# A change to a kernel

A Trainium2 kernel in raw Bass. Each change is traced through the code before it is run; then its result is given, and at the end why.

## The inputs

The reference program's inputs, by name, type and shape:

~~~text
x: float32 [16, 256, 256]
ctx_1024: float32 [16, 256, 256]
mask_Bx1x1xS2_ik0: int32 [16, 1, 1, 256]
L0_xattn_Wq: float32 [256, 256]
L0_xattn_bq: float32 [256]
L0_xattn_Wk: float32 [256, 256]
L0_xattn_bk: float32 [256]
L0_xattn_Wv: float32 [256, 256]
L0_xattn_bv: float32 [256]
L0_xattn_Wo: float32 [256, 256]
L0_xattn_bo: float32 [256]
L0_ffn_wg: float32 [256, 8]
L0_ffn_W: float32 [8, 256, 256]
L0_ffn_b: float32 [8, 256]
~~~

## The kernel

This version passes the check below. Parts that the changes do not touch are left out, as marked.

~~~python
from contextlib import ExitStack
import concourse.bass as bass
from concourse import mybir
P = 128
ALU = mybir.AluOpType
ACT = mybir.ActivationFunctionType
AX = mybir.AxisListType
F32 = mybir.dt.float32
BF16 = mybir.dt.bfloat16
I32 = mybir.dt.int32
U32 = mybir.dt.uint32
RING = 3
EPS = 1e-5
NEG = -1e9
FAR = 1e6
PAIRS = [(0, 0), (0, 1), (1, 0), (0, 2), (2, 0), (1, 1)]
def xattn_moe(nc, x, ctx_in, mask, wq, bq, wk, bk, wv, bv, wo, bo, wg, w_exp, b_exp, out):
    B, S, D = x.shape
    E = wg.shape[1]
    T = B * S
    CAP = T // E
    H = 16
    DEP = D // H
    KC = D // P
    TC = S // P
    HH = H // 2
    QUADS = 2 * H // 4
    TERM = len(PAIRS) * DEP
    MROW = TERM
    XROW = TERM + 3
    KROWS = XROW + 3
    SCALE = float(DEP) ** -0.5
# ... lines 33 to 38 stand in the diff
    m_v = mask.rearrange("b o u (c p) -> b (o u p) c", p=P)
    out_v = out.rearrange("b (c p) d -> b p c d", p=P)
    out_rows = out.rearrange("b s d -> (b s) d")
    split_d = nc.dram_tensor("split_d", (RING, 2, 3, H * DEP, S), BF16, kind="Internal").ap()
    maskp_d = nc.dram_tensor("maskp_d", (B, 3, S), BF16, kind="Internal").ap()
    negmax_d = nc.dram_tensor("negmax_d", (RING, 6, H, S), BF16, kind="Internal").ap()
    slots_d = nc.dram_tensor("slots_d", (T, ROW), F32, kind="Internal").ap()
    with ExitStack() as es:
        def sb(name, shape, dt=F32):
            return es.enter_context(nc.sbuf_tensor(name, shape, dt))
        def sem(name):
            return es.enter_context(nc.semaphore(name))
        w_sb = {n: sb(f"w{n}", [P, KC, D]) for n in "qkvo"}
        wg_sb = sb("wg_sb", [P, KC, E])
        bias_qk = sb("bias_qk", [P, 2, KC])
        bv_sb = sb("bv_sb", [P, D])
        bo_sb = sb("bo_sb", [P, D])
        ident = sb("ident", [P, P])
        tri = sb("tri", [P, P], BF16)
# ... lines 58 to 66 stand in the diff
        x_sb = sb("x_sb", [P, RING, TC, D])
        c_sb = sb("c_sb", [P, RING, TC, D])
        st1 = sb("st1", [P, TC, 6])
# ... lines 70 to 74 left out
        qk = sb("qk", [P, 2, KC, S])
        parts = sb("parts", [P, 2, 3, KC, S], BF16)
        qs = sb("qs", [P, RING, H, S], BF16)
        ks = sb("ks", [P, RING, H, S], BF16)
# ... lines 79 to 84 stand in the diff
        probs = sb("probs", [P, 4, 2 * S])
        av = sb("av", [P, 2, 2, S])
        rec = sb("rec", [P, 2, TC, HH])
# ... lines 88 to 105 left out
        loc = sb("loc", [P, TC, E])
        locv = sb("locv", [P, TC])
        slotf = sb("slotf", [P, TC])
# ... lines 109 to 126 stand in the diff
        x_landed = [sem(f"x_landed{s}") for s in range(RING)]
        c_landed = [sem(f"c_landed{s}") for s in range(RING)]
        mc_landed = [sem(f"mc_landed{s}") for s in range(RING)]
        xr_landed = [sem(f"xr_landed{s}") for s in range(RING)]
        split_out = [sem(f"split_out{s}") for s in range(RING)]
        stack_landed = [sem(f"stack_landed{s}") for s in range(RING)]
        nm_out = [sem(f"nm_out{h}") for h in range(2)]
# ... lines 134 to 141 stand in the diff
        TASKS = ["MTb", "CT", "C2T", "XT", "NT", "K", "O", "Q", "MTa", "V", "X2T", "C1T", "R", "L"]
        made = {t: sem(f"made_{t}") for t in TASKS}
        took = {t: sem(f"took_{t}") for t in TASKS}
# ... lines 145 to 151 stand in the diff
        p2_ready = sem("p2_ready")
        exp_done = sem("exp_done")
        pv_done = sem("pv_done")
        av_ready = [sem("av_ready0"), sem("av_ready1")]
        mbias_ready = sem("mbias_ready")
# ... lines 157 to 159 left out
        rs2_chain = sem("rs2_chain")
# ... lines 161 to 165 left out
        we_T = sem("we_T")
        weT_ready = sem("weT_ready")
        gn_ready = sem("gn_ready")
        gT_made = sem("gT_made")
        gT_ready = sem("gT_ready")
        y_made = sem("y_made")
        y_chain = sem("y_chain")
        gtok_ready = sem("gtok_ready")
        ROUTE1, ROUTE2 = 11, 6
        ROUTE = ROUTE1 + ROUTE2
# ... lines 176 to 183 stand in the diff
            return True if known is None else 0 <= known + stage < B
        def wait(eng, s, value):
            if isinstance(value, int) and value <= 0:
                return
            eng.wait_ge(s, value)
        def apart(eng):
            eng.sem_inc(passed, 1)
        def claim(pe, task, i, known):
            order = [t for t in TASKS if bank_of(t) is bank_of(task)]
            n = order.index(task)
            back = 0
            while True:
                n -= 1
                if n < 0:
                    n, back = len(order) - 1, back + 1
# ... lines 199 to 204 stand in the diff
        def slot_of(slot, stage):
            return (slot + stage) % RING
        block = es.enter_context(nc.Block())
        def looped(eng, turn):
            for i in range(-3, FULL[0]):
                turn(i, i, i % RING, lambda st, i=i: (i + st) // RING + 1)
            with eng.Fori(0, len(FULL) // RING) as j:
                for u in range(RING):
                    c = u + FULL[0]
                    turn(j * RING + c, None, c % RING, lambda st, c=c: j + ((c + st) // RING + 1))
            for i in range(FULL[-1] + 1, B + 1):
# ... lines 216 to 243 stand in the diff
                    sp.dma_start(x_sb[:, s], x_v[i + 3]).then_inc(x_landed[s], 16)
                    wait(sp, made["CT"], i + 1)
                    apart(sp)
# ... lines 247 to 260 stand in the diff
                    apart(sp)
                    wait(sp, p2_ready, H * i)
                    apart(sp)
                    for side, stack in ((0, qs), (1, ks)):
                        src = split_d[s, side].rearrange("r (h d) t -> r d h t", d=DEP)
                        for n, pair in enumerate(PAIRS):
                            sp.dma_start(stack[n * DEP:(n + 1) * DEP, s], src[pair[side]]).then_inc(stack_landed[s], 16)
# ... lines 268 to 292 stand in the diff
                    apart(sp)
                    sp.dma_start(out_v[i - 1], rows[:, s, :, 0:D]).then_inc(store_out[s], 16)
# ... lines 295 to 325 stand in the diff
            pool.wait_ge(pool_const, 4)
            g.affine_select(out=ident[:, :], in_=ident[:, :], compare_op=ALU.not_equal, fill=1.0,
                            base=0, pattern=[[-1, P]], channel_multiplier=1).then_inc(pool_const, 1)
            g.affine_select(out=tri[:, :], in_=tri[:, :], compare_op=ALU.is_gt, fill=0.0,
                            base=0, pattern=[[1, P]], channel_multiplier=-1).then_inc(pool_const, 1)
            g.iota(iota8[:, :, :], pattern=[[0, TC], [1, E]], base=0, channel_multiplier=0,
                   allow_small_or_imprecise_dtypes=True).then_inc(pool_const, 1)
            g.iota(tokf[:, :], pattern=[[P, TC]], base=-S, channel_multiplier=1,
                   allow_small_or_imprecise_dtypes=True).then_inc(pool_const, 1)
# ... lines 335 to 354 stand in the diff
                    g.tensor_scalar(rs1[:, 0], mv1[:, :, 1], EPS, None, ALU.add).then_inc(rs1_chain, 1)
                    pool.wait_ge(rs1_chain, 2 * (i + 3) + 1)
                    apart(pool)
                    g.tensor_tensor(rs1[:, 1], rs1[:, 0], expo[:, :], ALU.pow).then_inc(rs1_chain, 1)
                if has(0, i, known):
# ... lines 360 to 368 stand in the diff
                                    ALU.add).then_inc(xr_ready, 1)
                    pool.wait_ge(ln2_chain, 4 * i)
                    apart(pool)
                    g.tensor_scalar(rs2[:, :], mv2[:, :, 1], EPS, None, ALU.add).then_inc(rs2_chain, 1)
                    pool.wait_ge(rs2_chain, 3 * (i - 1) + 1)
                    apart(pool)
# ... lines 375 to 401 stand in the diff
                        g.indirect_dma_start(slots_d, bass.IndirectOffsetOnAxis(ap=sloti[:, s, t:t + 1], axis=0),
# ... lines 403 to 440 stand in the diff
                        if k == 0:
                            act.wait_ge(mbias_ready, i + 1)
                        c = k % 2
# ... lines 444 to 455 left out
                    if k == 2 and has(3, i, known):
                        evac("XT", i + 3, xnT[:, :, :].rearrange("p c t -> p (c t)"))
                    if k == 2 and has(-1, i, known):
# ... lines 459 to 493 stand in the diff
            dve.wait_ge(mask_landed, 16)
            v.tensor_scalar(mask_f[:, :], mask_i[:, :], NEG / SCALE, None, ALU.mult).then_inc(dve_const, 1)
            dve.wait_ge(dve_const, 3)
            v.tensor_copy(mask_p[:, 0], mask_f[:, :]).then_inc(dve_const, 1)
# ... lines 498 to 502 left out
            v.tensor_tensor(mask_p[:, 2], mask_f[:, :], mask_p[:, 1], ALU.subtract).then_inc(dve_const, 1)
            dve.wait_ge(pool_const, 8)
            def normalise(task, half, b):
                src = bank_of(task)[:, :].rearrange("p (q h e) -> p q h e", q=TC, e=32)
# ... lines 507 to 517 stand in the diff
                for t in range(TC):
                    dve.wait_ge(chain, 4 * b + t + 1)
                    apart(dve)
                    v.bn_aggr(mv[:, t], st[:, t]).then_inc(chain, 1)
            def turn(i, known, slot, rnd):
                sp1 = slot_of(slot, -1)
                for k in range(QUADS):
                    if has(1, i, known):
                        for h in (2 * k, 2 * k + 1):
# ... lines 527 to 529 left out
                            if h == HH:
                                wait(dve, made["MTb"], i + 1)
                            v.tensor_reduce(mx[:, h], P1[h % 2][:, :].rearrange("p (q t) -> p q t", q=TC),
# ... lines 533 to 546 stand in the diff
                        dve.wait_ge(rs1_chain, 2 * (i + 4))
                        wait(dve, made["XT"], i + 3)
                        for t in range(TC):
                            r = v.tensor_scalar(xn[:, t], x_sb[:, slot_of(slot, 3), t], mv1[:, t, 0:1],
                                                rs1[:, 1, t:t + 1], ALU.subtract, ALU.mult)
                        r.then_inc(xn_ready, 1)
# ... lines 553 to 569 stand in the diff
                        r.then_inc(x2n_ready, 1)
                    if k == 5 and has(1, i, known):
# ... lines 572 to 579 stand in the diff
                                        ALU.add).then_inc(took["V"], 1)
                    if k == 5 and has(0, i, known):
                        normalise("C1T", 0, i)
                    if k == 6 and has(-1, i, known):
# ... lines 584 to 591 left out
                        v.tensor_copy(lg[:, :, :], bank_of("R")[:, 0:TC * E].rearrange("p (q e) -> p q e", e=E)
                                      ).then_inc(took["R"], 1)
                        dve.wait_ge(took["R"], i)
# ... lines 595 to 601 stand in the diff
                        for t in range(TC):
                            step(v.max_index(topi[:, t], top[:, t], lg[:, t]))
# ... lines 604 to 614 left out
                    if k == 7 and has(-1, i, known):
# ... lines 616 to 625 left out
                        v.tensor_tensor(loc[:, :, :], bank_of("L")[:, 0:TC * E].rearrange("p (q e) -> p q e", e=E),
                                        oh[:, :, :], ALU.mult).then_inc(took["L"], 1)
# ... lines 628 to 637 left out
                        step(v.tensor_tensor(slotf[:, :], slotf[:, :], late[:, :], ALU.add))
                        steps_done()
# ... lines 640 to 678 stand in the diff
            pe.wait_ge(pool_const, 8)
            pe.wait_ge(dve_const, 7)
# ... lines 681 to 705 left out
            def negmax(task, half, b, i, known):
                pe.wait_ge(max_done, H * b + HH * (half + 1))
                claim(pe, task, i, known)
                for q in range(TC):
                    r = t_.transpose(bank_of(task)[0:HH, q * P:(q + 1) * P], mx[:, half * HH:(half + 1) * HH, q], ident[:, :])
# ... lines 711 to 719 stand in the diff
                        if k == 0:
                            pe.wait_ge(nm_landed[0][slot], 16 * rnd(0))
# ... lines 722 to 799 left out
                    if k == 7 and has(-1, i, known):
                        pe.wait_ge(route, ROUTE * (i - 1) + ROUTE1)
                        claim(pe, "L", i, known)
                        o = bank_of("L")[:, 0:TC * E]
# ... lines 804 to 846 stand in the diff
    import numpy as _np
    import concourse.bacc as _bacc
# ... lines 849 to 861 left out
~~~

## The check

Each version is built for the chip and then run in the instruction-level simulator with its race detector on. The run must end, and the outputs must be finite and agree with the reference within bounds. A version can fail by a data race, a semaphore race, a deadlock, NaN or inf, wrong values, a read of memory that it has not written, or a refusal by the build. The simulator fills memory that was never written with NaN and refuses most reads of bytes that still belong to an earlier tile.

## Change 1, to the kernel above

~~~diff
--- before.py
+++ after.py
@@ -33,6 +33,9 @@
     ROW = D + 4
     MEAN, RSTD, GATE, TOK = D, D + 1, D + 2, D + 3
     GT = CAP // P
+    FARR = 4
+    FARS = T // (FARR * P)
+    GR = 6
     assert S == 256 and D == 256 and KC == 2 and TC == 2 and KROWS <= P
     x_v = x.rearrange("b (c p) d -> b p c d", p=P)
     c_v = ctx_in.rearrange("b (c p) d -> b p c d", p=P)
@@ -58,9 +61,7 @@
         onesm = sb("onesm", [P, P], BF16)
         expo = sb("expo", [P, TC])
         iota8 = sb("iota8", [P, TC, E])
-        far = sb("far", [P, 8 * ROW])
         ones_row = sb("ones_row", [3, H * S], BF16)
-        zero_row = sb("zero_row", [3, H * S], BF16)
         mask_i = sb("mask_i", [B, S], I32)
         mask_f = sb("mask_f", [B, S])
         mask_p = sb("mask_p", [B, 3, S], BF16)
@@ -79,6 +80,7 @@
         v_sb = sb("v_sb", [P, RING, TC, H, 32])
         mx = sb("mx", [P, H, TC])
         nm = sb("nm", [HH, 2, S])
+        zeros = sb("zeros", [P, KC * S])
         nmp = sb("nmp", [HH, 2, 3, S], BF16)
         mask_c = sb("mask_c", [P, RING, TC], I32)
         mbias = sb("mbias", [P, RING, TC])
@@ -109,18 +111,25 @@
         late = sb("late", [P, TC])
         tokf = sb("tokf", [P, TC])
         sloti = sb("sloti", [P, RING, TC], U32)
-        g_rows = sb("g_rows", [P, 2, GT, ROW])
-        w_in = sb("w_in", [P, 2, KC, D])
-        be_sb = sb("be_sb", [P, 2, D])
-        weT = sb("weT", [P, 2, KC, D])
-        g_n = sb("g_n", [P, GT, D])
-        g_T = sb("g_T", [P, 2, KC, S])
+        g_rows = sb("g_rows", [P, GR, GT, ROW])
+        g_flat = g_rows[:, :, :, :].rearrange("p e g r -> p (e g r)")
+        w_in = g_flat[:, 0:E * KC * D].rearrange("p (e c h) -> p e c h", e=E, c=KC)
+        far = g_flat[:, E * KC * D:E * KC * D + FARR * ROW]
+        zero_row = probs[0:3].rearrange("p s t -> p (s t)").bitcast(BF16)
+        be_sb = sb("be_sb", [P, E, D])
+        weT = sb("weT", [P, E, KC, D])
+        spare = [ks[:, s].rearrange("p h t -> p (h t)").bitcast(F32) for s in range(RING)]
+        g_n = spare[0].rearrange("p (s g n) -> p s g n", s=2, g=GT)
+        g_T = spare[1].rearrange("p (s r c t) -> p s r c t", s=2, r=2, c=KC)
+        g_out = spare[2].rearrange("p (s g n) -> p s g n", s=2, g=GT)
         g_y = sb("g_y", [P, 2, D])
-        g_out = sb("g_out", [P, 2, GT, D])
-        g_tok = sb("g_tok", [P, 2, GT], U32)
+        g_tok = sb("g_tok", [P, E, GT], U32)
         bank = [es.enter_context(nc.psum_tensor(f"bank{n}", [P, 512], F32)) for n in range(8)]
         P1, P2, CB, M = bank[0:2], bank[2:5], bank[5], bank[6:8]
+        wqk_landed = sem("wqk_landed")
         w_landed = sem("w_landed")
+        we_landed = sem("we_landed")
+        far_out = sem("far_out")
         mask_landed = sem("mask_landed")
         maskp_out = sem("maskp_out")
         const_out = sem("const_out")
@@ -134,8 +143,7 @@
         nm_landed = [[sem(f"nm_landed{h}_{s}") for s in range(RING)] for h in range(2)]
         store_out = [sem(f"store_out{s}") for s in range(RING)]
         scat_out = [sem(f"scat_out{s}") for s in range(RING)]
-        g_landed = [sem(f"g_landed{s}") for s in range(2)]
-        we_landed = [sem(f"we_landed{s}") for s in range(2)]
+        g_landed = [sem(f"g_landed{e}") for e in range(E)]
         y_out = [sem(f"y_out{s}") for s in range(2)]
         pool_const = sem("pool_const")
         dve_const = sem("dve_const")
@@ -145,7 +153,10 @@
         ln1_chain = sem("ln1_chain")
         rs1_chain = sem("rs1_chain")
         xn_ready = sem("xn_ready")
-        split_chain = sem("split_chain")
+        high_done = {t: sem(f"high_done_{t}") for t in "QK"}
+        mid_done = {t: sem(f"mid_done_{t}") for t in "QK"}
+        split_done = sem("split_done")
+        nm_high = [sem("nm_high0"), sem("nm_high1")]
         p1_ready = sem("p1_ready")
         max_done = sem("max_done")
         nm_chain = [sem("nm_chain0"), sem("nm_chain1")]
@@ -176,8 +187,11 @@
         STACK_DMAS = 2 * len(PAIRS) + 2
         STAGE = {"XT": 3, "CT": 3, "K": 3, "Q": 3, "V": 1, "MTa": 1, "MTb": 0, "C1T": 0,
                  "C2T": -1, "NT": -1, "O": -1, "X2T": -1, "R": -1, "L": -1}
+        WTURN = {-3: range(0, E // 2), -2: range(E // 2, E)}
         FULL = range(1, B - 3)
         assert len(FULL) % RING == 0
+        def g_bank(e, r):
+            return ((P2[0], P2[1]), (P2[2], CB))[e % 2][r]
         def bank_of(task):
             return M[TASKS.index(task) % 2]
         def has(stage, i, known):
@@ -199,6 +213,8 @@
                 if known is not None and known - back < -3:
                     return
                 t = order[n]
+                if known is None and back and STAGE[t] < 0:
+                    return
                 if has(STAGE[t], i, None if known is None else known - back):
                     wait(pe, took[t], i - back + STAGE[t] + 1)
                     return
@@ -216,28 +232,27 @@
                 turn(i, i, i % RING, lambda st, i=i: (i + st) // RING + 1)
         @block.sync
         def _(sp):
-            for n, w in zip("qkvo", (wq, wk, wv, wo)):
-                sp.dma_start(w_sb[n][:, :, :], w.rearrange("(c p) n -> p c n", p=P)).then_inc(w_landed, 16)
-            sp.dma_start(wg_sb[:, :, :], wg.rearrange("(c p) e -> p c e", p=P)).then_inc(w_landed, 16)
-            for n, v in enumerate((bq, bk)):
-                sp.dma_start(bias_qk[:, n, :], v.rearrange("(c p) -> p c", p=P),
-                             allow_slow_non_contiguous=True).then_inc(w_landed, 16)
-            for t, v in ((bv_sb, bv), (bo_sb, bo)):
-                sp.dma_start(t[:, :], v.rearrange("(o n) -> o n", o=1).to_broadcast([P, D])).then_inc(w_landed, 16)
-            sp.dma_start(mask_i[:, :], mask.rearrange("b o u s -> (b o u) s")).then_inc(mask_landed, 16)
-            sp.wait_ge(pool_const, 1)
-            far_v = slots_d.rearrange("(n p r) c -> n p (r c)", p=P, r=8)
-            for n in range(T // (8 * P)):
-                sp.dma_start(far_v[n], far[:, :]).then_inc(const_out, 16)
+            for b in range(RING):
+                sp.dma_start(x_sb[:, b], x_v[b]).then_inc(x_landed[b], 16)
+                sp.dma_start(c_sb[:, b], c_v[b]).then_inc(c_landed[b], 16)
             sp.wait_ge(dve_const, 2)
             for s in range(RING):
-                sp.dma_start(negmax_d[s, 0:3].rearrange("r h t -> r (h t)"), zero_row[:, :]).then_inc(const_out, 16)
+                sp.dma_start(negmax_d[s, 0:3].rearrange("r h t -> r (h t)"), zero_row).then_inc(const_out, 16)
                 sp.dma_start(ks[XROW:KROWS, s].rearrange("r h t -> r (h t)"), ones_row[:, :]).then_inc(const_out, 16)
             sp.wait_ge(dve_const, 7)
             sp.dma_start(maskp_d, mask_p[:, :, :]).then_inc(maskp_out, 16)
             sp.wait_ge(maskp_out, 16)
+            def negmax_rows(half, b, s, rnd_b):
+                hs = slice(half * HH, (half + 1) * HH)
+                wait(sp, nm_chain[half], 2 * (b + 1))
+                apart(sp)
+                sp.dma_start(negmax_d[s, 3:6, hs].rearrange("r h t -> h r t"), nmp[:, half]).then_inc(nm_out[half], 16)
+                wait(sp, nm_out[half], 16 * (b + 1))
+                apart(sp)
+                sp.dma_start(qs[MROW:KROWS, s, hs].rearrange("r h t -> r (h t)"),
+                             negmax_d[s, :, hs].rearrange("r h t -> r (h t)")).then_inc(nm_landed[half][s], 16)
             def turn(i, known, slot, rnd):
-                if has(3, i, known):
+                if has(3, i, known) and not (known is not None and known + 3 < RING):
                     s = slot_of(slot, 3)
                     wait(sp, xn_ready, i + 1)
                     apart(sp)
@@ -247,14 +262,24 @@
                     sp.dma_start(c_sb[:, s], c_v[i + 3]).then_inc(c_landed[s], 16)
                 if has(-1, i, known):
                     s = slot_of(slot, -1)
-                    wait(sp, took["O"], i - 1)
+                    wait(sp, max_done, H * i)
                     apart(sp)
                     sp.dma_start(xr[:, s], x_v[i - 1]).then_inc(xr_landed[s], 16)
                 if has(1, i, known):
                     s = slot_of(slot, 1)
-                    wait(sp, mbias_ready, i - 1)
+                    wait(sp, max_done, H * i)
                     apart(sp)
                     sp.dma_start(mask_c[:, s], m_v[i + 1], allow_slow_non_contiguous=True).then_inc(mc_landed[s], 16)
+                if has(2, i, known):
+                    s = slot_of(slot, 2)
+                    wait(sp, split_done, 2 * (i + 3))
+                    apart(sp)
+                    wait(sp, stack_landed[s], 16 * STACK_DMAS * (rnd(2) - 1))
+                    apart(sp)
+                    sp.dma_start(split_d[s].rearrange("e r (c p) t -> p (e r c) t", p=P),
+                                 parts[:, :, :, :, :].rearrange("p e r c t -> p (e r c) t")).then_inc(split_out[s], 16)
+                if has(0, i, known):
+                    negmax_rows(1, i, slot, rnd(0))
                 if has(2, i, known):
                     s = slot_of(slot, 2)
                     wait(sp, split_out[s], 16 * rnd(2))
@@ -268,25 +293,8 @@
                     sp.dma_start(qs[MROW:MROW + 3, s].rearrange("r h t -> r (h t)"), ones_row[:, :]).then_inc(stack_landed[s], 16)
                     sp.dma_start(ks[MROW:MROW + 3, s], maskp_d[i + 2].rearrange("r (o t) -> r o t", o=1).to_broadcast([3, H, S])
                                  ).then_inc(stack_landed[s], 16)
-                for half, stage in ((1, 0), (0, 1)):
-                    if has(stage, i, known):
-                        s = slot_of(slot, stage)
-                        hs = slice(half * HH, (half + 1) * HH)
-                        wait(sp, nm_chain[half], 4 * (i + stage + 1))
-                        apart(sp)
-                        sp.dma_start(negmax_d[s, 3:6, hs].rearrange("r h t -> h r t"), nmp[:, half]).then_inc(nm_out[half], 16)
-                        wait(sp, nm_out[half], 16 * (i + stage + 1))
-                        apart(sp)
-                        sp.dma_start(qs[MROW:KROWS, s, hs].rearrange("r h t -> r (h t)"),
-                                     negmax_d[s, :, hs].rearrange("r h t -> r (h t)")).then_inc(nm_landed[half][s], 16)
-                if has(3, i, known):
-                    s = slot_of(slot, 3)
-                    wait(sp, split_chain, 4 * (i + 4))
-                    apart(sp)
-                    wait(sp, stack_landed[s], 16 * STACK_DMAS * (rnd(3) - 1) if known is None or rnd(3) > 1 else 0)
-                    apart(sp)
-                    sp.dma_start(split_d[s].rearrange("e r (c p) t -> p (e r c) t", p=P),
-                                 parts[:, :, :, :, :].rearrange("p e r c t -> p (e r c) t")).then_inc(split_out[s], 16)
+                if has(1, i, known):
+                    negmax_rows(0, i + 1, slot_of(slot, 1), rnd(1))
                 if has(-1, i, known):
                     s = slot_of(slot, -1)
                     wait(sp, took["O"], i)
@@ -295,31 +303,20 @@
             looped(sp, turn)
             for s in range(RING):
                 n = len(range(s, B, RING))
-                sp.wait_ge(store_out[s], 16 * n)
-                sp.wait_ge(scat_out[s], 32 * n)
-            sp.wait_ge(const_out, 16 * (T // (8 * P) + 2 * RING))
+                sp.wait_ge(scat_out[s], 32 * (n + 1))
             slots_v = slots_d.rearrange("(e g p) c -> e p g c", e=E, p=P)
-            def load(e, s, waited):
-                if waited:
-                    wait(sp, y_chain, 4 * (e - 1))
-                    apart(sp)
-                    wait(sp, we_T, e - 1)
-                    apart(sp)
-                sp.dma_start(g_rows[:, s], slots_v[e]).then_inc(g_landed[s], 16)
-                sp.dma_start(w_in[:, s], w_exp[e].rearrange("(c p) h -> p c h", p=P)).then_inc(we_landed[s], 16)
-                sp.dma_start(be_sb[:, s], b_exp[e:e + 1, :].to_broadcast([P, D]) if isinstance(e, int) else
-                             b_exp[bass.ds(e, 1), :].to_broadcast([P, D])).then_inc(we_landed[s], 16)
-            for e in range(2):
-                load(e, e, False)
-            with sp.Fori(1, E // 2) as j:
-                for s in range(2):
-                    load(j * 2 + s, s, True)
+            for e in range(E):
+                if e >= GR:
+                    sp.wait_ge(y_chain, 4 * (e - GR + 1))
+                sp.dma_start(g_rows[:, e % GR], slots_v[e]).then_inc(g_landed[e], 16)
             for s in range(2):
                 sp.wait_ge(y_out[s], 16 * GT * (E // 2))
         @block.gpsimd
         def _(pool):
             g = nc.gpsimd
-            g.memset(far[:, :], FAR).then_inc(pool_const, 1)
+            for s in range(RING):
+                pool.sem_inc(store_out[s], 16)
+            g.memset(far, FAR).then_inc(pool_const, 1)
             g.memset(expo[:, :], -0.5).then_inc(pool_const, 1)
             g.memset(ident[:, :], 0.0).then_inc(pool_const, 1)
             g.memset(tri[:, :], 1.0).then_inc(pool_const, 1)
@@ -335,20 +332,21 @@
             def negmax_parts(half, b):
                 c = nm_chain[half]
                 pool.wait_ge(took["MTb" if half else "MTa"], b + 1)
-                wait(pool, nm_out[half], 16 * b)
                 apart(pool)
-                g.tensor_copy(nmp[:, half, 0], nm[:, half]).then_inc(c, 1)
-                pool.wait_ge(c, 4 * b + 1)
-                apart(pool)
-                g.tensor_tensor(nm[:, half], nm[:, half], nmp[:, half, 0], ALU.subtract).then_inc(c, 1)
-                pool.wait_ge(c, 4 * b + 2)
-                apart(pool)
-                g.tensor_copy(nmp[:, half, 1], nm[:, half]).then_inc(c, 1)
-                pool.wait_ge(c, 4 * b + 3)
+                g.tensor_tensor(nmp[:, half, 1], nm[:, half], zeros[0:HH, 0:S], ALU.add).then_inc(c, 1)
+                pool.wait_ge(c, 2 * b + 1)
                 apart(pool)
                 g.tensor_tensor(nmp[:, half, 2], nm[:, half], nmp[:, half, 1], ALU.subtract).then_inc(c, 1)
+            def low_part(task, b):
+                side = 1 if task == "K" else 0
+                pool.wait_ge(mid_done[task], b + 1)
+                apart(pool)
+                g.tensor_tensor(parts[:, side, 2], qk[:, side], parts[:, side, 1], ALU.subtract).then_inc(split_done, 1)
             def turn(i, known, slot, rnd):
-                s3 = slot_of(slot, 3)
+                if known == -1:
+                    far_v = slots_d.rearrange("(n p r) c -> n p (r c)", p=P, r=FARR)
+                    for n in range(FARS):
+                        g.dma_start(far_v[n], far).then_inc(scat_out[n // 2] if n < 2 * RING else far_out, 16)
                 if has(3, i, known):
                     pool.wait_ge(ln1_chain, 4 * (i + 4))
                     apart(pool)
@@ -360,9 +358,8 @@
                     negmax_parts(1, i)
                 if has(-1, i, known):
                     s = slot_of(slot, -1)
-                    if known is not None and known == 1 or known is None:
-                        pass
-                    pool.wait_ge(w_landed, 16 * 9)
+                    if known is not None:
+                        pool.wait_ge(w_landed, 16 * 5)
                     pool.wait_ge(xr_landed[s], 16 * rnd(-1))
                     apart(pool)
                     g.tensor_tensor(xr[:, s], xr[:, s], bo_sb[:, :].rearrange("p (o n) -> p o n", o=1).to_broadcast([P, TC, D]),
@@ -375,27 +372,17 @@
                     g.tensor_tensor(rows[:, s, :, RSTD], rs2[:, :], expo[:, :], ALU.pow).then_inc(rs2_chain, 1)
                     g.tensor_copy(rows[:, s, :, MEAN], mv2[:, :, 0]).then_inc(rs2_chain, 1)
                 if has(3, i, known):
-                    pool.wait_ge(took["K"], i + 4)
-                    pool.wait_ge(took["Q"], i + 4)
-                    wait(pool, split_out[slot_of(slot, 2)], 16 * rnd(2) if known is None or known + 2 >= 0 else 0)
-                    apart(pool)
-                    g.tensor_copy(parts[:, :, 0], qk[:, :, :, :]).then_inc(split_chain, 1)
-                    pool.wait_ge(split_chain, 4 * (i + 3) + 1)
-                    apart(pool)
-                    g.tensor_tensor(qk[:, :, :, :], qk[:, :, :, :], parts[:, :, 0], ALU.subtract).then_inc(split_chain, 1)
+                    low_part("K", i + 3)
                 if has(1, i, known):
                     negmax_parts(0, i + 1)
                 if has(3, i, known):
-                    pool.wait_ge(split_chain, 4 * (i + 3) + 2)
-                    apart(pool)
-                    g.tensor_copy(parts[:, :, 1], qk[:, :, :, :]).then_inc(split_chain, 1)
-                    pool.wait_ge(split_chain, 4 * (i + 3) + 3)
-                    apart(pool)
-                    g.tensor_tensor(parts[:, :, 2], qk[:, :, :, :], parts[:, :, 1], ALU.subtract).then_inc(split_chain, 1)
+                    low_part("Q", i + 3)
                 if has(-1, i, known):
                     s = slot_of(slot, -1)
-                    if known is not None:
-                        pool.wait_ge(const_out, 16 * (T // (8 * P) + 2 * RING))
+                    if known == 1:
+                        pool.wait_ge(far_out, 16 * (FARS - 2 * RING))
+                        for n in range(RING):
+                            pool.wait_ge(scat_out[n], 32)
                     pool.wait_ge(rows_ready, i)
                     apart(pool)
                     for t in range(TC):
@@ -403,38 +390,58 @@
                                              rows[:, s, t, :], None, bounds_check=T - 1, oob_is_err=False
                                              ).then_inc(scat_out[s], 16)
             looped(pool, turn)
-            def finish(e, s):
-                pool.wait_ge(y_chain, 4 * (e + 1))
-                pool.wait_ge(gtok_ready, e + 1)
-                apart(pool)
+            for s in range(RING):
+                pool.wait_ge(store_out[s], 16 * (len(range(s, B, RING)) + 1))
+            for e in range(E):
                 for t in range(GT):
-                    g.indirect_dma_start(out_rows, bass.IndirectOffsetOnAxis(ap=g_tok[:, s, t:t + 1], axis=0),
-                                         g_out[:, s, t, :], None, bounds_check=T - 1, oob_is_err=False
-                                         ).then_inc(y_out[s], 16)
-            with pool.Fori(0, E // 2) as j:
-                for s in range(2):
-                    finish(j * 2 + s, s)
+                    if t % 2 == 0:
+                        pool.wait_ge(y_chain, 4 * e + 2 * (t // 2 + 1))
+                    g.indirect_dma_start(out_rows, bass.IndirectOffsetOnAxis(ap=g_tok[:, e, t:t + 1], axis=0),
+                                         g_out[:, e % 2, t, :], None, bounds_check=T - 1, oob_is_err=False
+                                         ).then_inc(y_out[e % 2], 16)
         @block.scalar
         def _(act):
             a = nc.scalar
             def evac(task, b, dst):
                 act.wait_ge(made[task], b + 1)
                 a.activation(dst, bank_of(task)[:, :], ACT.Copy).then_inc(took[task], 1)
-            def qk_evac(task, side, b):
+            def high_part(task, b, prev_out):
+                side = 1 if task == "K" else 0
                 act.wait_ge(made[task], b + 1)
-                wait(act, split_chain, 4 * b)
+                if prev_out is not None:
+                    wait(act, *prev_out)
                 for c in range(KC):
-                    r = a.activation(qk[:, side, c], bank_of(task)[:, c * S:(c + 1) * S], ACT.Identity,
+                    r = a.activation(parts[:, side, 0, c], bank_of(task)[:, c * S:(c + 1) * S], ACT.Identity,
                                      bias=bias_qk[:, side, c:c + 1])
-                r.then_inc(took[task], 1)
+                r.then_inc(high_done[task], 1)
+            def mid_part(task, b):
+                side = 1 if task == "K" else 0
+                act.wait_ge(took[task], b + 1)
+                a.activation(parts[:, side, 1], qk[:, side], ACT.Copy).then_inc(mid_done[task], 1)
             def neg_evac(task, half, b):
                 act.wait_ge(made[task], b + 1)
-                wait(act, nm_chain[half], 4 * b)
-                a.activation(nm[:, half], bank_of(task)[0:HH, 0:S], ACT.Copy, scale=-1.0).then_inc(took[task], 1)
+                wait(act, nm_out[half], 16 * b)
+                a.activation(nmp[:, half, 0], bank_of(task)[0:HH, 0:S], ACT.Copy, scale=-1.0).then_inc(nm_high[half], 1)
             def sums_evac(half, b, quads):
                 act.wait_ge(pv_done, quads)
-                wait(act, made["C2T" if half else "C1T"], b)
+                wait(act, made["C1T"], b + half)
                 a.activation(av[:, half], CB[:, :].rearrange("p (g t) -> p g t", g=2), ACT.Copy).then_inc(av_ready[half], 1)
+            def weights(e):
+                act.wait_ge(we_T, e + 1)
+                a.activation(weT[:, e].rearrange("p c f -> p (c f)"), CB[:, :] if e % 2 else P2[0][:, :], ACT.Copy).then_inc(weT_ready, 1)
+            for n, w in (("k", wk), ("q", wq)):
+                act.dma_start(w_sb[n][:, :, :], w.rearrange("(c p) n -> p c n", p=P)).then_inc(wqk_landed, 16)
+            for n, v in enumerate((bq, bk)):
+                act.dma_start(bias_qk[:, n, :], v.rearrange("(c p) -> p c", p=P),
+                              allow_slow_non_contiguous=True).then_inc(wqk_landed, 16)
+            act.dma_start(mask_i[:, :], mask.rearrange("b o u s -> (b o u) s")).then_inc(mask_landed, 16)
+            act.dma_start(w_in[:, :, :, :], w_exp.rearrange("e (c p) h -> p e c h", p=P)).then_inc(we_landed, 16)
+            for n, w in (("v", wv), ("o", wo)):
+                act.dma_start(w_sb[n][:, :, :], w.rearrange("(c p) n -> p c n", p=P)).then_inc(w_landed, 16)
+            act.dma_start(wg_sb[:, :, :], wg.rearrange("(c p) e -> p c e", p=P)).then_inc(w_landed, 16)
+            for t, v in ((bv_sb, bv), (bo_sb, bo)):
+                act.dma_start(t[:, :], v.rearrange("(o n) -> o n", o=1).to_broadcast([P, D])).then_inc(w_landed, 16)
+            act.dma_start(be_sb[:, :, :], b_exp.rearrange("(o e) d -> o e d", o=1).to_broadcast([P, E, D])).then_inc(we_landed, 16)
             def turn(i, known, slot, rnd):
                 for k in range(QUADS):
                     if has(0, i, known):
@@ -459,35 +466,40 @@
                         evac("NT", i - 1, anT[:, :, :].rearrange("p c t -> p (c t)"))
                     if k == 3 and has(3, i, known):
                         if known is not None:
-                            act.wait_ge(w_landed, 16 * 9)
-                        qk_evac("K", 1, i + 3)
+                            act.wait_ge(wqk_landed, 16 * 4)
+                        prev = (split_out[slot_of(slot, 2)], 16 * rnd(2)) if known is None or known + 2 >= 0 else None
+                        high_part("K", i + 3, prev)
                     if k == 4 and has(3, i, known):
-                        qk_evac("Q", 0, i + 3)
+                        mid_part("K", i + 3)
+                        high_part("Q", i + 3, None)
                     if k == 4 and has(1, i, known):
                         neg_evac("MTa", 0, i + 1)
                     if k == 4 and has(0, i, known):
                         sums_evac(0, i, QUADS * i + QUADS // 2)
+                    if k == 5 and has(3, i, known):
+                        mid_part("Q", i + 3)
                     if k == 5 and has(-1, i, known):
                         evac("X2T", i - 1, x2T[:, :, :].rearrange("p c t -> p (c t)"))
                     if k == 7 and has(-1, i, known):
                         act.wait_ge(route, ROUTE * (i - 1) + ROUTE1)
                         a.activation(le[:, :, :], ld[:, :, :], ACT.Exp).then_inc(le_ready, 1)
+                if known is not None and known in WTURN:
+                    for e in WTURN[known]:
+                        weights(e)
             looped(act, turn)
-            def expert(e, s):
-                act.wait_ge(we_T, e + 1)
-                a.activation(weT[:, s].rearrange("p c f -> p (c f)"), M[s][:, :], ACT.Copy).then_inc(weT_ready, 1)
+            for e in range(E):
                 for r in range(2):
                     act.wait_ge(gT_made, 2 * e + r + 1)
-                    a.activation(g_T[:, r].rearrange("p c t -> p (c t)"), P1[r][:, :], ACT.Copy).then_inc(gT_ready, 1)
-            with act.Fori(0, E // 2) as j:
-                for s in range(2):
-                    expert(j * 2 + s, s)
+                    if e >= 2:
+                        act.wait_ge(y_made, 2 * (e - 2) + r + 1)
+                    a.activation(g_T[:, e % 2, r].rearrange("p c t -> p (c t)"), P1[r][:, :], ACT.Copy).then_inc(gT_ready, 1)
         @block.vector
         def _(dve):
             v = nc.vector
             v.memset(ones_row[:, :], 1.0).then_inc(dve_const, 1)
-            v.memset(zero_row[:, :], 0.0).then_inc(dve_const, 1)
+            v.memset(zero_row, 0.0).then_inc(dve_const, 1)
             v.memset(onesm[:, :], 1.0)
+            v.memset(zeros[:, :], 0.0)
             v.memset(seen[:, :, :], 0.0)
             for s in range(RING):
                 v.memset(v_sb[:, s], 1.0)
@@ -507,11 +519,26 @@
                 dve.wait_ge(made[task], b + 1)
                 v.reciprocal(rec[:, half], src[:, :, :, DEP]).then_inc(rec_done[half], 1)
                 dve.wait_ge(rec_done[half], b + 1)
-                wait(dve, made["NT"], b)
+                if half == 0:
+                    wait(dve, made["NT"], b)
                 v.tensor_tensor(an[:, :, half * P:(half + 1) * P].rearrange("p q (h d) -> p q h d", d=DEP),
                                 src[:, :, :, 0:DEP],
                                 rec[:, half].rearrange("p q (h o) -> p q h o", o=1).to_broadcast([P, TC, HH, DEP]),
                                 ALU.mult).then_inc(took[task], 1)
+            def rest(task, b):
+                side = 1 if task == "K" else 0
+                dve.wait_ge(high_done[task], b + 1)
+                wait(dve, split_done, 2 * b)
+                for c in range(KC):
+                    r = v.scalar_tensor_tensor(out=qk[:, side, c], in0=bank_of(task)[:, c * S:(c + 1) * S],
+                                               scalar=bias_qk[:, side, c:c + 1], in1=parts[:, side, 0, c],
+                                               op0=ALU.add, op1=ALU.subtract)
+                r.then_inc(took[task], 1)
+            def neg_rest(task, half, b):
+                dve.wait_ge(nm_high[half], b + 1)
+                wait(dve, nm_chain[half], 2 * b)
+                v.scalar_tensor_tensor(out=nm[:, half], in0=bank_of(task)[0:HH, 0:S], scalar=-1.0,
+                                       in1=nmp[:, half, 0], op0=ALU.mult, op1=ALU.subtract).then_inc(took[task], 1)
             def statistics(src, st, mv, chain, b):
                 for t in range(TC):
                     v.bn_stats(st[:, t], src[:, t]).then_inc(chain, 1)
@@ -533,14 +560,14 @@
                                             AX.X, ALU.max).then_inc(max_done, 1)
                     if k == 0 and has(3, i, known):
                         dve.wait_ge(x_landed[slot_of(slot, 3)], 16 * rnd(3))
-                        wait(dve, rs1_chain, 2 * (i + 3))
-                        wait(dve, xn_ready, i + 3)
                         statistics(x_sb[:, slot_of(slot, 3)], st1, mv1, ln1_chain, i + 3)
-                    if k == 0 and has(1, i, known):
+                    if k == 3 and has(1, i, known):
                         s = slot_of(slot, 1)
                         dve.wait_ge(mc_landed[s], 16 * rnd(1))
-                        wait(dve, exp_done, H * (i - 1))
+                        wait(dve, exp_done, H * i)
                         v.tensor_scalar(mbias[:, s], mask_c[:, s], NEG, None, ALU.mult).then_inc(mbias_ready, 1)
+                    if k == 0 and has(0, i, known):
+                        neg_rest("MTb", 1, i)
                     if k == 1 and has(-1, i, known):
                         normalise("C2T", 1, i - 1)
                     if k == 1 and has(3, i, known):
@@ -553,17 +580,21 @@
                     if k == 3 and has(-1, i, known):
                         dve.wait_ge(made["O"], i)
                         dve.wait_ge(xr_ready, i)
-                        if known is None or known >= 4:
-                            dve.wait_ge(store_out[sp1], 16 * (rnd(-1) - 1))
-                            dve.wait_ge(scat_out[sp1], 32 * (rnd(-1) - 1))
+                        dve.wait_ge(store_out[sp1], 16 * rnd(-1))
+                        dve.wait_ge(scat_out[sp1], 32 * rnd(-1))
                         v.tensor_tensor(rows[:, sp1, :, 0:D], bank_of("O")[:, :].rearrange("p (q n) -> p q n", q=TC),
                                         xr[:, sp1], ALU.add).then_inc(took["O"], 1)
                         dve.wait_ge(took["O"], i)
-                        wait(dve, rs2_chain, 3 * (i - 1))
                         statistics(rows[:, sp1, :, 0:D], st2, mv2, ln2_chain, i - 1)
+                    if k == 3 and has(3, i, known):
+                        rest("K", i + 3)
+                    if k == 4 and has(3, i, known):
+                        rest("Q", i + 3)
+                    if k == 4 and has(1, i, known):
+                        neg_rest("MTa", 0, i + 1)
                     if k == 4 and has(-1, i, known):
                         dve.wait_ge(rs2_chain, 3 * i)
-                        wait(dve, made["X2T"], i - 1)
+                        wait(dve, made["C1T"], i)
                         for t in range(TC):
                             r = v.tensor_scalar(x2n[:, t], rows[:, sp1, t, 0:D], rows[:, sp1, t, MEAN:MEAN + 1],
                                                 rows[:, sp1, t, RSTD:RSTD + 1], ALU.subtract, ALU.mult)
@@ -572,8 +603,8 @@
                         s = slot_of(slot, 1)
                         dve.wait_ge(made["V"], i + 2)
                         if known is not None:
-                            dve.wait_ge(w_landed, 16 * 9)
-                        wait(dve, pv_done, QUADS * (i - 1))
+                            dve.wait_ge(w_landed, 16 * 5)
+                        wait(dve, pv_done, QUADS * i)
                         v.tensor_tensor(v_sb[:, s, :, :, 0:DEP],
                                         bank_of("V")[:, :].rearrange("p (c h d) -> p c h d", c=TC, d=DEP),
                                         bv_sb[:, :].rearrange("p (o h d) -> p o h d", o=1, d=DEP).to_broadcast([P, TC, H, DEP]),
@@ -595,7 +626,6 @@
                         apart(dve)
                         for t in range(TC):
                             step(v.max(top[:, t], lg[:, t]))
-                        wait(dve, made["L"], i - 1)
                         step(v.tensor_copy(seen[:, 0], seen[:, TC]))
                         steps_done()
                         apart(dve)
@@ -640,39 +670,34 @@
                         v.tensor_copy(sloti[:, sp1], slotf[:, :]).then_inc(rows_ready, 1)
                         assert n[0] == ROUTE
             looped(dve, turn)
-            def finish(e, s, j):
-                if not isinstance(j, int) or j > 0:
-                    dve.wait_ge(y_out[s], 16 * GT * j)
-                v.tensor_copy(g_tok[:, s], g_rows[:, s, :, TOK]).then_inc(gtok_ready, 1)
-                dve.wait_ge(we_landed[s], 32 * (j + 1))
+            dve.wait_ge(we_landed, 32)
+            def slots_normed(e):
+                dve.wait_ge(g_landed[e], 16)
+                if e >= 2:
+                    dve.wait_ge(gT_made, 2 * (e - 1))
+                for t in range(GT):
+                    v.tensor_scalar(g_n[:, e % 2, t], g_rows[:, e % GR, t, 0:D], g_rows[:, e % GR, t, MEAN:MEAN + 1],
+                                    g_rows[:, e % GR, t, RSTD:RSTD + 1], ALU.subtract, ALU.mult).then_inc(gn_ready, 1)
+            slots_normed(0)
+            for e in range(E):
+                if e + 1 < E:
+                    slots_normed(e + 1)
+                if e >= 2:
+                    dve.wait_ge(y_out[e % 2], 16 * GT * (e // 2))
+                v.tensor_copy(g_tok[:, e], g_rows[:, e % GR, :, TOK])
                 for r in range(2):
                     dve.wait_ge(y_made, 2 * e + r + 1)
-                    v.tensor_tensor(g_y[:, :, :], P2[r][:, :].rearrange("p (q n) -> p q n", q=2),
-                                    be_sb[:, s].rearrange("p (o n) -> p o n", o=1).to_broadcast([P, 2, D]),
+                    if 2 * e + r:
+                        dve.wait_ge(y_chain, 4 * e + 2 * r)
+                    v.tensor_tensor(g_y[:, :, :], g_bank(e, r)[:, :].rearrange("p (q n) -> p q n", q=2),
+                                    be_sb[:, e].rearrange("p (o n) -> p o n", o=1).to_broadcast([P, 2, D]),
                                     ALU.add).then_inc(y_chain, 1)
                     dve.wait_ge(y_chain, 4 * e + 2 * r + 1)
                     for q in range(2):
                         t = 2 * r + q
-                        o = v.scalar_tensor_tensor(out=g_out[:, s, t], in0=g_y[:, q], scalar=g_rows[:, s, t, GATE:GATE + 1],
-                                                   in1=g_rows[:, s, t, 0:D], op0=ALU.mult, op1=ALU.add)
+                        o = v.scalar_tensor_tensor(out=g_out[:, e % 2, t], in0=g_y[:, q], scalar=g_rows[:, e % GR, t, GATE:GATE + 1],
+                                                   in1=g_rows[:, e % GR, t, 0:D], op0=ALU.mult, op1=ALU.add)
                     o.then_inc(y_chain, 1)
-                    if r == 0:
-                        dve.wait_ge(y_chain, 4 * e + 2)
-            def pair(j):
-                for s in range(2):
-                    e = j * 2 + s
-                    dve.wait_ge(g_landed[s], 16 * (j + 1))
-                    wait(dve, gT_made, 2 * e)
-                    if not isinstance(e, int) or e > 0:
-                        dve.wait_ge(y_chain, 4 * e)
-                    for t in range(GT):
-                        r = v.tensor_scalar(g_n[:, t], g_rows[:, s, t, 0:D], g_rows[:, s, t, MEAN:MEAN + 1],
-                                            g_rows[:, s, t, RSTD:RSTD + 1], ALU.subtract, ALU.mult)
-                    r.then_inc(gn_ready, 1)
-                    finish(e, s, j)
-            pair(0)
-            with dve.Fori(1, E // 2) as j:
-                pair(j)
         @block.tensor
         def _(pe):
             t_ = nc.tensor
@@ -711,9 +736,10 @@
                 r.then_inc(made[task], 1)
             def turn(i, known, slot, rnd):
                 if known is not None and known == -3:
-                    pe.wait_ge(w_landed, 16 * 9)
+                    pe.wait_ge(wqk_landed, 16 * 4)
                 if known is not None and known == -1:
-                    pe.wait_ge(const_out, 16 * (T // (8 * P) + 2 * RING))
+                    pe.wait_ge(w_landed, 16 * 5)
+                    pe.wait_ge(const_out, 16 * 2 * RING)
                 for k in range(QUADS):
                     g, c = k // 2, k % 2
                     if has(0, i, known):
@@ -804,43 +830,41 @@
                         t_.matmul(o, tri[:, :], oh[:, :, :].rearrange("p q e -> p (q e)"), start=True, stop=False)
                         t_.matmul(o, onesm[:, :], seen[:, 0:TC, :].rearrange("p q e -> p (q e)"), start=False, stop=True
                                   ).then_inc(made["L"], 1)
+                if known is not None and known in WTURN:
+                    pe.wait_ge(we_landed, 32)
+                    for e in WTURN[known]:
+                        if e >= 2:
+                            pe.wait_ge(weT_ready, e - 1)
+                        for c in range(KC):
+                            for f in range(KC):
+                                r = t_.transpose((CB if e % 2 else P2[0])[:, c * D + f * P:c * D + (f + 1) * P],
+                                                 w_in[:, e, f, c * P:(c + 1) * P], ident[:, :])
+                        r.then_inc(we_T, 1)
             looped(pe, turn)
-            def expert(e, s, j):
-                pe.wait_ge(we_landed[s], 32 * (j + 1))
-                if isinstance(e, int):
-                    pe.wait_ge(took["L"], B)
-                    pe.wait_ge(took["R"], B)
-                if not isinstance(e, int) or e >= 2:
-                    pe.wait_ge(weT_ready, e - 1)
-                    pe.wait_ge(y_made, 2 * (e - 1))
-                for c in range(KC):
-                    for f in range(KC):
-                        r = t_.transpose(M[s][:, c * D + f * P:c * D + (f + 1) * P], w_in[:, s, f, c * P:(c + 1) * P], ident[:, :])
-                r.then_inc(we_T, 1)
-                pe.wait_ge(gn_ready, e + 1)
-                for r2 in range(2):
-                    if not isinstance(e, int) or e > 0:
-                        pe.wait_ge(gT_ready, 2 * e + (r2 - 1))
-                    for c in range(KC):
-                        for q in range(2):
-                            r = t_.transpose(P1[r2][:, c * S + q * P:c * S + (q + 1) * P],
-                                             g_n[:, 2 * r2 + q, c * P:(c + 1) * P], ident[:, :])
-                    r.then_inc(gT_made, 1)
-                pe.wait_ge(weT_ready, e + 1)
-                for r2 in range(2):
-                    pe.wait_ge(gT_ready, 2 * e + (r2 + 1))
-                    if not isinstance(e, int) or e > 0:
-                        pe.wait_ge(y_chain, 4 * e + (2 * r2 - 3))
+            def slots_T(e):
+                for r in range(2):
+                    if e >= 1:
+                        pe.wait_ge(gT_ready, 2 * (e - 1) + r + 1)
+                    for q in range(2):
+                        pe.wait_ge(gn_ready, GT * e + 2 * r + q + 1)
+                        for c in range(KC):
+                            o = t_.transpose(P1[r][:, c * S + q * P:c * S + (q + 1) * P],
+                                             g_n[:, e % 2, 2 * r + q, c * P:(c + 1) * P], ident[:, :])
+                    o.then_inc(gT_made, 1)
+            pe.wait_ge(weT_ready, E)
+            slots_T(0)
+            for e in range(E):
+                if e + 1 < E:
+                    slots_T(e + 1)
+                for r in range(2):
+                    pe.wait_ge(gT_ready, 2 * e + r + 1)
+                    if e >= 2:
+                        pe.wait_ge(y_chain, 4 * (e - 2) + 2 * r + 1)
                     for q in range(2):
                         for c in range(KC):
-                            r = t_.matmul(P2[r2][:, q * D:(q + 1) * D], g_T[:, r2, c, q * P:(q + 1) * P], weT[:, s, c, :],
-                                          start=(c == 0), stop=(c == KC - 1))
-                    r.then_inc(y_made, 1)
-            for s in range(2):
-                expert(s, s, 0)
-            with pe.Fori(1, E // 2) as j:
-                for s in range(2):
-                    expert(j * 2 + s, s, j)
+                            o = t_.matmul(g_bank(e, r)[:, q * D:(q + 1) * D], g_T[:, e % 2, r, c, q * P:(q + 1) * P],
+                                          weT[:, e, c, :], start=(c == 0), stop=(c == KC - 1))
+                    o.then_inc(y_made, 1)
 _INS = ["x", "ctx_1024", "mask_Bx1x1xS2_ik0", "L0_xattn_Wq", "L0_xattn_bq", "L0_xattn_Wk", "L0_xattn_bk",
         "L0_xattn_Wv", "L0_xattn_bv", "L0_xattn_Wo", "L0_xattn_bo", "L0_ffn_wg", "L0_ffn_W", "L0_ffn_b"]
 def kernel(**inputs):
~~~

### Trace

1. Hunks in order.
- Constants: FARR, FARS, GR added. SBUF: `far` and `zero_row` leave; `zeros` enters; `g_rows` gets GR slots; `w_in` and `far` become views of it; `zero_row` views `probs`; `g_n`, `g_T`, `g_out` view `ks`; `be_sb`, `weT`, `g_tok` get E slots.
- Semaphores: `wqk_landed`, `far_out`, `high_done`, `mid_done`, `split_done`, `nm_high`, per-expert `g_landed`.
- `claim` gains an early return.
- SP: preloads, reordered turn, new tail.
- Pool: far stores, shorter splits, new scatter tail.
- ACT: weight loads, high and mid parts, `weights(e)`.
- DVE: `rest`, `neg_rest`, dropped waits, expert tail.
- PE: weight transposes at turns -3 and -2, pipelined tail.

2. Sizes. The tail indexes `2 * r + q`, so GT is 4; with E=8, B=16, S=256: T=4096, CAP=512, ROW=260. `g_flat` holds 6*4*260=6240 floats; `w_in` takes 4096 and `far` 1040, ending at 5136. `probs` gives 4*512 floats = 4096 bf16 = H*S. A `ks` slot is 4096 bf16 = 2048 floats, exactly each of `g_n`, `g_T` and `g_out`. Listed growth nets a few hundred bytes, so no sum is formed.

3. Does `zero_row` get overwritten early? PE waits `const_out, 16 * 2 * RING` at turn -1, and exps start at turn 0 behind PE's `p2_ready`. Six DMAs give 96. Closed. The first `negmax_rows(0, 0, ...)` is behind `MTa` of turn -1, also after that wait.

4. K/Q splitting. ACT writes part 0, DVE `rest` writes `qk` and raises `took`, ACT writes part 1, Pool writes part 2. `rest` waits `split_done, 2 * b`, which protects `qk`. `high_part("K")` at turn i waits for batch i+2's `split_out`; SP issues that DMA in turn i after `split_done, 2 * (i + 3)`, satisfied by turn i-1. No cycle. DVE waits for `made["O"]` before `rest("K")`; K and O are on different M banks, so by the task list O needs no `took["K"]`. `bias_qk` reaches DVE through ACT's wait for 64 on `wqk_landed`.

5. Negmax. ACT writes `nmp` part 0 after `nm_out, 16 * b`; DVE writes `nm` after `nm_chain, 2 * b`; Pool adds `zeros` and subtracts. `zeros` is set by DVE before any `took`, which Pool waits on. Closed.

6. Dropped DVE waits. `made["L"]` before `seen`: the previous turn read L's bank, so DVE had to be past that matmul. `rs1_chain` and `rs2_chain`: the previous turn's normalising steps waited for those values. `an` half 1 follows half 0, which waits `made["NT"]`. `x2n` waits `made["C1T"], i`; X2T precedes C1T in the task list. Closed as far as the printed order goes.

7. `claim` returns in the loop for `MTb` (previous user R) and `CT` (previous user L). For MTb, `max_done >= H * (i + 1)` includes the k=7 maxima, after R's copy at k=6. For CT, L is read at k=7 after those maxima. A later P1 claim would cover it if CT stands at k=1; the CT call is left out. Undecided.

8. Weight transposes use P2[0] and CB at turns -3 and -2 with `weT_ready, e - 1`. ACT copies at the end of the same turns. PE's first stage-0 use follows ACT evacuations of turn -1. Closed.

9. Expert tail. At e=6, SP waits `y_chain` 4 (expert 0 done), which DVE reaches before it needs `g_landed[6]` at the start of trip e=5. `g_n` parity waits `gT_made, 2 * (e - 1)`; `g_T` waits `y_made`; g_bank waits `4 * (e - 2) + 2 * r + 1`. At e=2, `g_out` waits 64 on `y_out[0]`, four scatters. The last trip e=7 has no slots_normed(8). Closed.

10. Far stores. At turn -1 Pool issues FARS = 4096/512 = 8 DMAs: n=0,1 on `scat_out[0]`, 2,3 on `scat_out[1]`, 4,5 on `scat_out[2]`, 6,7 on `far_out`. The memset is covered by `pool_const, 4`. Who waits for them before Pool scatters rows into the same `slots_d`?

11. The intended wait is `if known == 1:` with `far_out` 32 and all three `scat_out` at 32. `looped` makes static turns `range(-3, FULL[0])`. FULL is `range(1, B - 3)`, so they are -3, -2, -1, 0. Turn 1 is the first Fori trip, called with `None`. After the loop, known is 13 to 16. So `known == 1` is never true and none of these waits is emitted.

12. Is the order supplied elsewhere? In the old code PE's turn -1 wait on `const_out` included the far stores; now its count is only the six constant DMAs. In turn 1 DVE waits `scat_out[sp1], 32 * rnd(-1)`: batch 0, slot 0, value 32, covering n=0,1 only. It then writes `rows`, and `rows_ready` releases Pool's batch 0 scatter. Stores n=2 to 7 remain unwaited. Each covers 512 rows, one expert's capacity, so a token of batch 0 sent to any expert from 2 to 7 writes rows one of them also writes. Turn 2 covers n=2,3 and turn 3 n=4,5, but `far_out`, which n=6,7 raise, never gets a wait from anyone.

13. Both are SWDGE DMAs issued by Pool. The Trainium skill's DMA page says two DMAs through the same engine or queue are not ordered in their writes, and that only the completion semaphore orders them. The late strongly ordered increment of a scatter is not a wait before that scatter. Two overlapping writes into `slots_d` are unordered; if the far store lands last, a routed token is lost.

14. The end has the same gap. SP waits `scat_out[s], 32 * (n + 1)`, then loads `slots_v[e]` into `g_rows`. `far_out` is absent. Loads of experts 6 and 7 read rows of n=6,7, and loads into g_rows slots 3 and 4 (floats 3120 to 5199) overwrite `far`'s bytes 4096 to 5135 without a wait for its last two readers.

15. `store_out` starts at 16 from Pool; turn 1 waits 16, and the first store comes only after `took["O"]`, so different increments cannot meet it. Moved `w_landed` waits: DVE waits 80 at turns -1 and 0, and Pool follows DVE's `took`, so `bo_sb` is ordered.

16. Ranking: the unordered far store against batch 0's scatter comes first and is present on every schedule; the missing `far_out` wait at the tail is next; CT's claim is only possible. The far stores are issued two turns earlier and would usually have landed, so values would likely be right, and a detector that takes one queue's DMAs as ordered would miss it. The forecast is a data race in DRAM on `slots_d`.

Verdict before the run: it fails with a data race (chance of passing: 36 in 100).

### Result

The version failed with a data race.

~~~text
RaceCondition: Single-core race (core 0)
WRITE(slots_d) without proper synchronization with prior op WRITE(slots_d) that updates far_out to 16, but this WRITE only waited on far_out >= 0. Both are SDMA packets (numbered per (queue, engine) ring, over the whole run, in the order their producers registered them): prior is packets on SWDGE queue 0 (qPoolDynamic) engines 0,1,2,3,4,5,6,7,8,9,10,11,12,13,14,15 (#6 on engine 0); current is packet #8 on SWDGE queue 0 (qPoolDynamic) engine 0: same ring (engine 0), but no packet from #6 up to (not including) #8 carries DMB or WB, and a bit on the later packet itself orders nothing before it. R [cut]
Prior Instruction I-550 :  PL DMACopy out=[dt.float32@slots_d_set+798720:[[1040, 128], [1, 1040]]] in=[dt.float32@g_rows_set+4096:[[6240, 128], [1, 1040]]] queue=qPoolDynamic mode=Copy oob_is_err=True cce_op=AluOpType.bypass single_packet=False ant_dge_precooked=False  update:S[far_out]+=16
Current Instruction I-673 :  PL DMACopy out=[dt.float32@slots_d_set:[[260, 4096], [1, 260]]] in=[dt.float32@rows_set:[[1560, 128], [1, 260]], dt.uint32@sloti_set:[[6, 128], [1, 1]], R[Pool_val_4095_671]] queue=qPoolDynamic mode=Copy oob_is_err=False cce_op=AluOpType.bypass single_packet=False ant_dge_precooked=False  update:S[scat_out0]+=16
~~~

## Trying a fix

Steps 10 to 12 found it. I-550 is far store n=6 (798720 = 6 * 512 * 260, source offset 4096); I-673 is batch 0's scatter. "far_out >= 0" confirms step 11: `known == 1` never holds. The wait must move to static turn 0, outside `has(-1, i, known)`.

~~~diff
--- before.py
+++ after.py
@@ -378,10 +378,10 @@
                 if has(3, i, known):
                     low_part("Q", i + 3)
+                if known == 0:
+                    pool.wait_ge(far_out, 16 * (FARS - 2 * RING))
+                    for n in range(RING):
+                        pool.wait_ge(scat_out[n], 32)
                 if has(-1, i, known):
                     s = slot_of(slot, -1)
-                    if known == 1:
-                        pool.wait_ge(far_out, 16 * (FARS - 2 * RING))
-                        for n in range(RING):
-                            pool.wait_ge(scat_out[n], 32)
                     pool.wait_ge(rows_ready, i)
                     apart(pool)
~~~

Turn 0 is traced once, after the eight far stores of turn -1 and before every scatter. The counts are exact: 32 on `far_out` and on each `scat_out`. All scatters then follow the far stores, and SP's final waits on scatters also order its tail loads behind them. The far stores wait for nothing later, so no deadlock arises. The main risk is a fault hidden so far, such as CT's claim after L, whose call is left out. Chance of passing: 79 in 100.

The patched version passed the check.

The pass confirms that the wait at `known == 0` orders the far stores before the scatters; the patched version was not run on a chip. It cures the fault, giving up overlap of those stores with Pool's turn 1 work. "must move to static turn 0" is too strong: turn -1, after the stores, would also serve. Pool's `w_landed` wait has the same slip, since `known is not None` first emits it at turn 13; step 15's order covers it.

## Why change 1 failed

The Trainium skill's DMA page gives the rule: a DMA's write is not ordered after an earlier DMA's write on the same engine and queue, so the issuing engine should wait on the first one's completion semaphore before it issues the later one; in this kernel a wait made by an engine that the issuer follows served too. The first kernel had that order through PE's turn -1 wait, `const_out` for 16 * (4 + 6) = 160. On a chip nothing would order the pair either, so a late FAR row could replace a token's row.

The trace in hindsight. Steps 11 and 12 decided it, and they hold. The pairs of n=2 to 5 and n=7 with batch 0's scatter are equally unguarded in the code but not named by the message. Step 14 calls positions 4096 to 5135 of `g_flat` bytes; they are floats. It also overstates the tail's gap. All 16 engines post the increments of an SWDGE scatter, each after that engine's earlier writes, so on a chip the scatter counts that SP waits for also cover n=6 and 7. The message names no tail load.

The `far_out` wait that step 14 misses before the tail loads needed no line of its own either: SP's final `scat_out` waits need Pool's scatters, which in the patched version follow the `far_out` wait.

Step 7 rested on the left-out CT call. The patched version keeps that early return, so the check did not object to it; the chip is not thereby settled.

To carry over. When a one-time wait is guarded by a compile-time turn number and the turns are partly unrolled and partly a runtime loop, list the values the guard receives and confirm that the wait is emitted before the first dependent DMA. Two DMAs of one Pool queue that write the same DRAM rows still need the first one's completion waited for, by Pool or by an engine that Pool follows, before the second is issued.
